# A change to a kernel

A Trainium2 kernel in raw Bass. Each change is traced through the code before it is run; then its result is given, and at the end why.

## The inputs

The reference program's inputs, by name, type and shape:

~~~text
L0_attn_x: float32 [4, 1024, 128]
L0_attn_Uq: float32 [8, 16, 32]
L0_attn_Vq: float32 [8, 32, 16]
L0_attn_bq: float32 [8, 16]
L0_attn_Uk: float32 [8, 16, 32]
L0_attn_Vk: float32 [8, 32, 16]
L0_attn_bk: float32 [8, 16]
L0_attn_Uv: float32 [8, 16, 32]
L0_attn_Vv: float32 [8, 32, 16]
L0_attn_bv: float32 [8, 16]
L0_ffn_ln_w: float32 [128]
L0_ffn_ln_b: float32 [128]
L0_ffn_router_w: float32 [128, 8]
L0_ffn_gate_w: float32 [8, 128, 256]
L0_ffn_up_w: float32 [8, 128, 256]
L0_ffn_down_w: float32 [8, 256, 128]
L0_ffn_sh_gate: float32 [128, 256]
L0_ffn_sh_up: float32 [128, 256]
L0_ffn_sh_down: float32 [256, 128]
~~~

## The kernel

This version passes the check below. Parts that the changes do not touch are left out, as marked.

~~~python
import concourse.bass as bass
from concourse import mybir
from contextlib import ExitStack
def build_kernel(nc, x, UqT, Vq, bq, UkT, Vk, bk, UvT, Vv, bv, ln_w, ln_b, router_w,
                 gate_w, up_w, down_w, sh_gate, sh_up, sh_down, out):
    F32, BF16 = mybir.dt.float32, mybir.dt.bfloat16
    I32, U32 = mybir.dt.int32, mybir.dt.uint32
    ALU, ACT, AX = mybir.AluOpType, mybir.ActivationFunctionType, mybir.AxisListType
    ds = bass.ds
    nc.disable_value_cache = True
    P = 128
    B, S, D = x.shape
    H, R, DH = Vq.shape
    E, _, I = gate_w.shape
    NT, TB = B * S // P, S // P
    CH = 512
    TC = CH // P
    NCH = B * S // CH
    HG = 4
    G = H // HG
    IC = I // P
    NS = -(-(B * S + E * (P - 1)) // P)
    EPS, SCALE = 1e-5, float(DH) ** -0.5
    Q_PART = (0, 0, 0, 1, 1, 2)
    K_PART = (0, 1, 2, 0, 1, 0)
    NPART, NSLOT = 3, len(Q_PART)
    KR = NSLOT * DH
    KM = KR + NPART
    VM = 32
    UPB = G * 2 * TB
    QUADS = HG * TB * 2 // 4
    LEAD = 5
    ROW = D + 2
# ... lines 34 to 40 left out
    NPRE, NTB = len(PRE_AT), len(TILE_AT)
    NBT = -(-(NS - NPRE) // NTB)
    NS = NPRE + NBT * NTB
# ... lines 44 to 53 left out
    split_scr = nc.dram_tensor("split_scr", [2, NPART, D, B * S], BF16, kind="Internal").ap()
# ... lines 55 to 59 left out
    with ctx:
        def sb(name, shape, dt=F32):
            return ctx.enter_context(nc.sbuf_tensor(name, shape, dt))
        def sem(name):
            return ctx.enter_context(nc.semaphore(name))
        QS = sb("QS", [P, 2, H, S], BF16)
        KS = sb("KS", [P, 2, H, S], BF16)
        VALL = sb("VALL", [P, NT, H, DH + 1])
        RES = sb("RES", [P, NT, D])
        ZALL = sb("ZALL", [P, NT, ROW])
        XFT = sb("XFT", [P, B * S])
        U1 = sb("U1", [P, 7168])
        XN = U1[:, 0:1024].rearrange("p (s t d) -> p s t d", s=2, t=TC)
        XNT = U1[:, 1024:2048].rearrange("p (s n) -> p s n", s=2)
        QF = U1[:, 2048:4096].rearrange("p (s k n) -> p s k n", s=2, k=2)
        PARTS = U1[:, 4096:7168].bitcast(BF16).rearrange("p (s k a n) -> p s k a n", s=2, k=2, a=NPART)
        TH = U1[:, 0:1024].rearrange("p (c n) -> p c n", c=IC)
        HID = U1[:, 1024:3072].rearrange("p (s c n) -> p s c n", s=2, c=IC)
# ... lines 78 to 81 left out
        INC = U1[:, 3328:3584].rearrange("p (e t) -> p e t", e=E)
        PR = U1[:, 0:4096].rearrange("p (s j n) -> p s j n", s=4, j=2)
        VST = U1[:, 4096:6144].rearrange("p (g t j m) -> p g t j m", g=G, t=TB, j=HG)
        OSB = U1[:, 6144:6656]
# ... lines 86 to 93 stand in the diff
        XS = U2[:, 2304:2304 + 2 * ROW].rearrange("p (s n) -> p s n", s=2)
        XET = U2[:, 1792:2048].rearrange("p (s n) -> p s n", s=2)
        OTM = U2[:, 1536:1792].rearrange("p (t h d) -> p t h d", t=TC, h=HG)
        YS = U2[:, 2048:2304].rearrange("p (s n) -> p s n", s=2)
        WGU = sb("WGU", [P, E, 2 * I])
        WD = sb("WD", [P, E, IC, D])
        SHGU = sb("SHGU", [P, 2 * I])
        SHD = sb("SHD", [P, IC, D])
        RW = sb("RW", [P, E])
# ... lines 103 to 106 left out
        LNC = sb("LNC", [P, 2])
        BVR = sb("BVR", [P, D])
        IDF = sb("IDF", [P, P])
        IDB = sb("IDB", [P, P], BF16)
# ... lines 111 to 119 stand in the diff
        OH = sb("OH", [P, NT, E])
        SCO = sb("SCO", [P, 2, NT])
        ZER = sb("ZER", [P, E * NT])
        CNT = sb("CNT", [P, E])
# ... lines 124 to 135 left out
        PS = ctx.enter_context(nc.psum_tensor("PS", [P, 8, CH], F32))
        x_in = [sem(f"x_in{s}") for s in range(2)]
        w_in, w2_in, w3_in, consts = sem("w_in"), sem("w2_in"), sem("w3_in"), sem("consts")
        fac_bd, wqkv_ps, wqkv_ready = sem("fac_bd"), sem("wqkv_ps"), sem("wqkv_ready")
# ... lines 140 to 146 stand in the diff
        parts_out = [sem(f"parts_out{s}") for s in range(2)]
        stack_in = sem("stack_in")
        sh_gu, sh_th, sh_h, sh_y, sh_add = (sem(n) for n in ("sh_gu", "sh_th", "sh_h", "sh_y", "sh_add"))
        mxl_done, tanh_done, score_done, oh_done, rank_ps, place_done = (sem(n) for n in (
            "mxl_done", "tanh_done", "score_done", "oh_done", "rank_ps", "place_done"))
        tile_expert = sem("tile_expert")
        zero_out, scat_out = sem("zero_out"), sem("scat_out")
        xs_in = [sem(f"xs_in{s}") for s in range(2)]
        ys_out = [sem(f"ys_out{s}") for s in range(2)]
        tile_th, tile_h = sem("tile_th"), sem("tile_h")
        yg_in, routed_add = sem("yg_in"), sem("routed_add")
        a_ps, a_max, nm_done, nm_in = (sem(n) for n in ("a_ps", "a_max", "nm_done", "nm_in"))
        misc_ps, misc_read = sem("misc_ps"), sem("misc_read")
        s_ps, p_done, pv_done, o_ev, o_done = (sem(n) for n in ("s_ps", "p_done", "pv_done", "o_ev", "o_done"))
# ... lines 161 to 164 left out
        N_STACK = 2 * NSLOT
        FREE = 1
        A_FREE = 2
        def misc(b, ix):
            return ix if b is None else b * len(BAT_IX) + (len(PRE_IX) + ix)
        def tile(b, k):
            return k if b is None else b * NTB + (NPRE + k)
        def tile_pair(b, k):
            return k // 2 if b is None else b * (NTB // 2) + (NPRE + k) // 2
        GATE, UP = slice(0, IC), slice(IC, 2 * IC)
        class Steps:
            def __init__(self, eng, s):
                self.eng, self.sem, self.n, self.off = eng, s, 0, 0
            def done(self, ins):
                self.n += 1
                ins.then_inc(self.sem, 1)
                self.eng.wait_ge(self.sem, self.off + self.n)
            def enter(self, i, k):
                self.off, self.mark, self.k = i * k, self.n, k
            def leave(self, times):
                assert self.n - self.mark == self.k, self.n - self.mark
                self.n, self.off = self.mark + self.k * times, 0
        def quads_of(u):
# ... lines 188 to 195 stand in the diff
            load_x(0, 0)
            load_x(0, 1)
            for k, (u, v) in enumerate(((UqT, Vq), (UkT, Vk), (UvT, Vv))):
                sp.dma_start(FAC[:, k, 0, :, :], v.rearrange("(g h) r d -> (h r) g d", g=G)).then_inc(w_in, 16)
                sp.dma_start(FAC[:, k, 1, :, :], u.rearrange("(g h) r d -> (h r) g d", g=G)).then_inc(w_in, 16)
            for k, t in enumerate((bq, bk)):
                sp.dma_start(BQK[:, k:k + 1], t.rearrange("h (d o) -> (h d) o", o=1)).then_inc(w_in, 16)
            sp.dma_start(BVR[:, :], bv.rearrange("h d -> (h d)").partition_broadcast(P)).then_inc(w_in, 16)
            for k, t in enumerate((ln_w, ln_b)):
                sp.dma_start(LNC[:, k:k + 1], t.rearrange("(d o) -> d o", o=1)).then_inc(w_in, 16)
            sp.dma_start(RW[:, :], router_w).then_inc(w_in, 16)
            for b in range(1, B):
                for s in range(2):
                    sp.wait_ge(x_in[s], 16 * b)
                    load_x(b, s)
            sp.wait_ge(consts, 1)
            sp.dma_start(slot_x.rearrange("(p a) d -> p a d", p=P),
# ... lines 213 to 242 stand in the diff
                for kind, k in use.values():
                    if kind == "gu":
                        sp.wait_ge(misc_read, misc(b, ix[kind, k] + 1))
                        load_rows(b, k + 2)
                    if kind == "yx" and (b is not None or k):
                        sp.wait_ge(misc_read, misc(b, ix[kind, k] + 1))
                        sp.dma_start(slot_y[ds(tile(b, k - 1) * P, P), :], YS[:, (k - 1) % 2, :]).then_inc(ys_out[(k - 1) % 2], 16)
                    if kind == "nm":
                        sp.wait_ge(misc_read, misc(b, ix[kind, k] + 1))
                        g, par = k % 2, 0 if b is None else (b + k // 2) % 2
                        for a in range(NPART):
                            sp.dma_start(QS[KR + a:KR + a + 1, par, g * HG:(g + 1) * HG, :],
                                         NMT[a * HG:(a + 1) * HG, :]).then_inc(nm_in, 16)
            sp.wait_ge(scat_out, 16 * NT)
            load_rows(None, 0)
            load_rows(None, 1)
# ... lines 259 to 265 stand in the diff
            sp.wait_ge(routed_add, 2)
# ... lines 267 to 281 stand in the diff
            nc.gpsimd.memset(NHALF[:, :], -0.5)
            nc.gpsimd.memset(IDB[:, :], 0.0)
            o.done(nc.gpsimd.memset(ONE[:, :], 1.0))
            for m in (IDF, IDB):
# ... lines 286 to 293 left out
            o.done(nc.gpsimd.affine_select(out=mask, in_=mask, compare_op=ALU.is_ge, fill=0.0, base=R - 1,
                                           pattern=[[R, HG], [0, DH]], channel_multiplier=-1))
            NF = 6 * G
            pool.wait_ge(w_in, 16 * N_W)
            nc.gpsimd.tensor_tensor(FACBD[:, :, :, :, :, :].rearrange("p k f g j d -> p (k f g) j d"),
# ... lines 299 to 322 stand in the diff
                           allow_small_or_imprecise_dtypes=True)
            nc.gpsimd.iota(TIDX[:, :, :], pattern=[[1, NS], [0, E]], base=0, channel_multiplier=0,
                           allow_small_or_imprecise_dtypes=True).then_inc(consts, 1)
            pool.wait_ge(place_done, 1)
            pool.wait_ge(zero_out, 16)
            for t in range(NT):
# ... lines 329 to 336 stand in the diff
                                      VALL[:, ds(b * TB, TB), g * HG:(g + 1) * HG, :]).then_inc(vst_done, 1)
            stage_v(0, 0)
# ... lines 339 to 349 stand in the diff
                    pool.indirect_dma_start(out=ZALL[:, t, 0:D], out_offset=None, in_=slot_y[:, :],
                                            in_offset=bass.IndirectOffsetOnAxis(ap=DSTI[:, t:t + 1], axis=0)).then_inc(yg_in, 16)
            def add(t0, t1):
# ... lines 353 to 396 stand in the diff
                    s = (k or 0) % 2
                    if kind in ("yx", "gu", "ht", "nm"):
# ... lines 399 to 405 stand in the diff
                    if kind == "gu":
                        nc.scalar.activation(THR[:, s, :], PS[:, 7, 0:I], ACT.Tanh, scale=XS[:, s, D:D + 1]).then_inc(tile_th, 1)
                    if kind == "ht":
# ... lines 409 to 423 stand in the diff
                exp(b, 0, 0)
                exp(b, 0, 1)
                for u in range(UPB):
# ... lines 427 to 431 left out
                    if u + 1 < UPB:
                        exp(b, u + 1, 1)
# ... lines 434 to 441 stand in the diff
            batch(B - 1, END_USE, END_IX)
# ... lines 443 to 457 stand in the diff
                nc.vector.tensor_scalar(RSTD[:, s, :], MV[:, s, :, 1], EPS, None, ALU.add).then_inc(var_done, 1)
            def normalize(src, dst, s):
                for j in range(TC):
                    last = nc.vector.tensor_scalar(dst(j), src(j), MV[:, s, j, 0:1], RSTD[:, s, j:j + 1],
                                                   ALU.subtract, ALU.mult)
                return last
            dve.wait_ge(wqkv_ps, 1)
            for g in range(G):
                half = slice(g * HG * DH, (g + 1) * HG * DH)
# ... lines 467 to 504 stand in the diff
            dve.wait_ge(mxl_done, 1)
            o.done(nc.vector.tensor_tensor(OH[:, :, :], LG[:, :, :], per_t(MXL[:, :]), ALU.is_equal))
            o.done(nc.vector.tensor_tensor(OH[:, :, :], OH[:, :, :], PREF[:, :, :], ALU.mult))
# ... lines 508 to 534 left out
            o.done(nc.vector.tensor_tensor(TIDX[:, :, :], TIDX[:, :, :],
                                           ENDT[:, :].unsqueeze(1).to_broadcast([P, NS, E]), ALU.is_ge))
            o.done(nc.vector.tensor_reduce(TEF[:, :], TIDX[:, :, :], AX.X, ALU.add))
            nc.vector.tensor_scalar(TEI[:, :], TEF[:, :], float(E - 1), None, ALU.min).then_inc(tile_expert, 1)
# ... lines 539 to 581 stand in the diff
                    part = NMP[:, slot, :, a, :]
                    ins = nc.vector.tensor_copy(part, rest)
                    if a < NPART - 1:
                        o.done(ins)
                        o.done(nc.vector.tensor_tensor(rest, rest, part, ALU.subtract))
                ins.then_inc(nm_done, 1)
            def tile_hidden(b, k):
# ... lines 589 to 591 left out
                nc.vector.scalar_tensor_tensor(HR[:, s, :], HR[:, s, :], XS[:, s, D + 1:D + 2], PS[:, 7, I:2 * I], ALU.mult,
                                               ALU.mult).then_inc(misc_read, 1)
            def output(b, j, ix):
                g, qh = divmod(j, 2)
# ... lines 596 to 600 left out
                nc.vector.tensor_tensor(OTM[:, :, :, :], o_t[:, :, :, 0:DH],
                                        REC[:, :, :].unsqueeze(3).to_broadcast([P, TC, HG, DH]), ALU.mult).then_inc(misc_read, 1)
                dve.wait_ge(misc_read, misc(b, ix["out", j] + 1))
                dst = RES[:, ds(b * TB + qh * TC, TC), g * HG * DH:(g + 1) * HG * DH]
                nc.vector.tensor_tensor(dst, dst, OTM[:, :, :, :].rearrange("p t h d -> p t (h d)"),
                                        ALU.add).then_inc(o_done, 1)
            def batch(b, last, use, ix, tile_at):
                for n in range(4 * UPB):
# ... lines 609 to 611 left out
                    if kind == "gu":
                        tile_hidden(b, k)
# ... lines 614 to 620 stand in the diff
                kind, k = PRE_USE.get(n - HID_AFTER, (None, None))
                if kind == "gu":
                    tile_hidden(None, k)
            for b in range(B - 1):
                batch(b, False, BAT_USE, BAT_IX, TILE_AT)
            batch(B - 1, True, END_USE, END_IX, ())
# ... lines 627 to 634 stand in the diff
                for g in range(G):
                    last = mm(PS[g * GD:(g + 1) * GD, 0, k * GD:(k + 1) * GD],
                              FACBD[:, k, 0, g].rearrange("p j d -> p (j d)"),
                              FACBD[:, k, 1, g].rearrange("p j d -> p (j d)"), start=True, stop=True)
# ... lines 639 to 708 stand in the diff
                if ahead % 2 == 0 and j == 0:
                    pe.wait_ge(stack_in, b * (16 * N_STACK) + (ahead // 2 + 1) * (16 * N_STACK))
                par = 0 if b is None else (b + ahead // 2) % 2
# ... lines 712 to 716 left out
            def write_misc(b, use, ix, n):
# ... lines 718 to 723 left out
                if kind == "yx":
# ... lines 725 to 730 left out
                    last = nc.tensor.transpose(PS[:, 7, D:D + P], XS[:, s, 0:D], IDF[:, :])
                if kind == "gu":
                    mm(PS[:, 7, :], XET[:, s, :], WGU[:, experts[tile(b, k)], :], start=True, stop=True).then_inc(misc_ps, 1)
                    load_expert(tile(b, k) + 1)
                    return
                if kind == "ht":
                    for i in range(IC):
                        last = nc.tensor.transpose(PS[:, 7, i * P:(i + 1) * P], HR[:, s, i * P:(i + 1) * P], IDF[:, :])
                if kind == "nm":
                    pe.wait_ge(nm_done, (0 if b is None else b * 2) + (k + 1))
                    rows = PS[0:NPART * HG, 7, :].bitcast(BF16)
                    for t in range(TB):
# ... lines 743 to 756 stand in the diff
                    head = g * HG + 2 * hp + j
                    last = mm(PS[:, 2 * hp + j, :], KS[0:KM, b % 2, head, kt * P:(kt + 1) * P],
                              QS[0:KM, b % 2, head, qh * CH:(qh + 1) * CH], start=True, stop=True)
                last.then_inc(s_ps, 1)
            def values(b, u, part):
# ... lines 762 to 769 stand in the diff
                for j in range(HG):
                    last = mm(PS[j * VM:(j + 1) * VM, 6, q], VST[:, g, kt, j, :], PR[:, (u % 2) * 2 + j // 2, j % 2, q],
                              start=(kt == 0 and part == 0), stop=(kt == TB - 1 and part == 1))
                if part == 1:
                    last.then_inc(pv_done, 1)
            def batch(b, last, use, ix):
                scores(b, 0, 0)
                scores(b, 0, 1)
                for u in range(UPB):
                    for gap in range(4):
# ... lines 780 to 784 left out
                        if not last or n + 4 * (QUADS + LEAD) < 8 * QUADS:
                            block(b, n)
# ... lines 787 to 793 stand in the diff
            for n in range(PRE_GAPS):
# ... lines 795 to 822 left out
~~~

## The check

Each version is built for the chip and then run in the instruction-level simulator with its race detector on. The run must end, and the outputs must be finite and agree with the reference within bounds. A version can fail by a data race, a semaphore race, a deadlock, NaN or inf, wrong values, a read of memory that it has not written, or a refusal by the build. The simulator fills memory that was never written with NaN and refuses most reads of bytes that still belong to an earlier tile.

## Change 1, to the kernel above

~~~diff
--- before.py
+++ after.py
@@ -86,8 +86,6 @@
         U2 = sb("U2", [P, 2308 + 256])
         FACBD = U2[:, 0:6 * G * HG * DH].rearrange(
             "p (k f g j d) -> p k f g j d", k=3, f=2, g=G, j=HG)
-        ZS = U2[:, 0:1024].rearrange("p (s t d) -> p s t d", s=2, t=TC)
-        XTS = U2[:, 1024:2048].rearrange("p (s n) -> p s n", s=2)
         THR = U2[:, 0:512].rearrange("p (s n) -> p s n", s=2)
         HR = U2[:, 512:1024].rearrange("p (s n) -> p s n", s=2)
         HRT = U2[:, 1024:1536].rearrange("p (s n) -> p s n", s=2)
@@ -111,9 +109,9 @@
         TRI = sb("TRI", [P, P])
         ONE = sb("ONE", [P, P])
         ONEB = sb("ONEB", [NPART, P], BF16)
-        ST = sb("ST", [P, 2, TC, 6])
-        MV = sb("MV", [P, 2, TC, 2])
-        RSTD = sb("RSTD", [P, 2, TC])
+        ST = sb("ST", [P, 4, TC, 6])
+        MV = sb("MV", [P, 4, TC, 2])
+        RSTD = sb("RSTD", [P, 4, TC])
         NHALF = sb("NHALF", [P, TC])
         LG = sb("LG", [P, NT, E])
         MXL = sb("MXL", [P, NT])
@@ -140,7 +138,7 @@
         var_done, rstd_done = sem("var_done"), sem("rstd_done")
         dve_past, pool_past = sem("dve_past"), sem("pool_past")
         dve_steps, pool_steps = sem("dve_steps"), sem("pool_steps")
-        xn_done, z_done, zcopy_done, res_done = (sem(n) for n in ("xn_done", "z_done", "zcopy_done", "res_done"))
+        xn_done, z_done, res_done = (sem(n) for n in ("xn_done", "z_done", "res_done"))
         xnT_ps, xnT_ev, qkv_ps, qk_ev, v_ev = (sem(n) for n in ("xnT_ps", "xnT_ev", "qkv_ps", "qk_ev", "v_ev"))
         zT_ps, xfT_ev, lg_ps = (sem(n) for n in ("zT_ps", "xfT_ev", "lg_ps"))
         rest_done, part1_done, parts_done = sem("rest_done"), sem("part1_done"), sem("parts_done")
@@ -188,8 +186,6 @@
             return divmod(u + QUADS + LEAD, QUADS)
         @block.sync
         def _(sp):
-            for s in parts_out + ys_out + [nm_in]:
-                sp.sem_inc(s, FREE)
             def load_x(b, s):
                 t = ds(b * (2 * TC) + s * TC, TC)
                 sp.dma_start(RES[:, t, :], x_t[:, t, :]).then_inc(x_in[s], 16)
@@ -213,30 +209,32 @@
                          ZER[:, 0:ROW].unsqueeze(1).to_broadcast([P, NS + 2, ROW])).then_inc(zero_out, 16)
             sp.dma_start(KS[KR:KM, :, :, :].rearrange("p a h t -> p (a h t)").rearrange("p (n m) -> p n m", m=P),
                          ONEB[:, :].unsqueeze(1).to_broadcast([NPART, 2 * H * S // P, P])).then_inc(ones_in, 16)
-            with sp.Fori(0, B) as b:
-                for s in range(2):
-                    sp.wait_ge(parts_done, b * 2 + (s + 1 + FREE))
-                    for k in range(2):
-                        sp.dma_start(split_scr[k, :, :, ds(b * S + s * CH, CH)].rearrange("a p n -> p a n"),
-                                     PARTS[:, s, k]).then_inc(parts_out[s], 16)
             def load_stack(b, par):
                 for slot in range(NSLOT):
                     rows = slice(slot * DH, (slot + 1) * DH)
                     for k, (T, part) in enumerate(((QS, Q_PART), (KS, K_PART))):
                         src = split_scr[k, part[slot], :, ds(b * S, S)].rearrange("(h d) t -> d h t", h=H)
                         sp.dma_start(T[rows, par, :, :], src).then_inc(stack_in, 16)
-            for s in range(2):
-                sp.wait_ge(parts_out[s], 16 * 2 * B + FREE)
-            load_stack(0, 0)
-            sp.dma_start(SHGU[:, 0:I], sh_gate).then_inc(w2_in, 16)
-            sp.dma_start(SHGU[:, I:2 * I], sh_up).then_inc(w2_in, 16)
-            sp.dma_start(SHD[:, :, :], sh_down.rearrange("(c p) d -> p c d", p=P)).then_inc(w2_in, 16)
+            for b in range(B):
+                for s in range(2):
+                    sp.wait_ge(parts_done, b * 2 + s + 1)
+                    for k in range(2):
+                        sp.dma_start(split_scr[k, :, :, b * S + s * CH:b * S + (s + 1) * CH].rearrange("a p n -> p a n"),
+                                     PARTS[:, s, k]).then_inc(parts_out[s], 16)
+                for s in range(2):
+                    sp.wait_ge(parts_out[s], 32 * (b + 1))
+                if b == 1:
+                    sp.wait_ge(stack_in, 16 * N_STACK)
+                if b < 2:
+                    load_stack(b, b)
+                if b == 0:
+                    sp.dma_start(SHGU[:, 0:I], sh_gate).then_inc(w2_in, 16)
+                    sp.dma_start(SHGU[:, I:2 * I], sh_up).then_inc(w2_in, 16)
+                    sp.dma_start(SHD[:, :, :], sh_down.rearrange("(c p) d -> p c d", p=P)).then_inc(w2_in, 16)
             sp.dma_start(WGU[:, :, 0:I], gate_w.rearrange("e d i -> d e i")).then_inc(w3_in, 16)
             sp.dma_start(WGU[:, :, I:2 * I], up_w.rearrange("e d i -> d e i")).then_inc(w3_in, 16)
             for c in range(IC):
                 sp.dma_start(WD[:, :, c, :], down_w[:, c * P:(c + 1) * P, :].rearrange("e p d -> p e d")).then_inc(w3_in, 16)
-            sp.wait_ge(stack_in, 16 * N_STACK)
-            load_stack(1, 1)
             def load_rows(b, k):
                 sp.dma_start(XS[:, k % 2, :], slot_x[ds(tile(b, k) * P, P), :]).then_inc(xs_in[k % 2], 16)
             def follow(b, use, ix):
@@ -259,7 +257,7 @@
             follow(None, PRE_USE, PRE_IX)
             with sp.Fori(0, B - 2) as b:
                 follow(b, BAT_USE, BAT_IX)
-                sp.wait_ge(pv_done, b * UPB + (UPB + FREE))
+                sp.wait_ge(pv_done, b * UPB + (UPB))
                 load_stack(b + 2, b % 2)
             follow(B - 2, BAT_USE, BAT_IX)
             follow(B - 1, END_USE, END_IX)
@@ -267,15 +265,13 @@
             for b in range(B - 1):
                 sp.dma_start(out_t[:, b * TB:(b + 1) * TB, :], RES[:, b * TB:(b + 1) * TB, :]).then_inc(out_stored, 16)
             for qh in range(2):
-                sp.wait_ge(o_done, (B - 1) * 4 + 3 + qh + FREE)
+                sp.wait_ge(o_done, (B - 1) * 4 + 3 + qh)
                 t = slice((B - 1) * TB + qh * TC, (B - 1) * TB + (qh + 1) * TC)
                 sp.dma_start(out_t[:, t, :], RES[:, t, :]).then_inc(out_stored, 16)
             sp.wait_ge(out_stored, 16 * (B + 1))
         @block.gpsimd
         def _(pool):
             o = Steps(pool, pool_steps)
-            for s in (parts_done, res_done, zcopy_done):
-                pool.sem_inc(s, FREE)
             nc.gpsimd.memset(ZER[:, :], 0.0)
             nc.gpsimd.memset(ONEB[:, :], 1.0).then_inc(consts, 1)
             nc.gpsimd.memset(IDF[:, :], 0.0)
@@ -299,24 +295,24 @@
                                     FAC[:, :].rearrange("p k f g d -> p (k f g) d").unsqueeze(2).to_broadcast([P, NF, HG, DH]),
                                     mask.unsqueeze(1).to_broadcast([P, NF, HG, DH]), ALU.mult).then_inc(fac_bd, 1)
             nc.gpsimd.memset(VALL[:, :, :, DH:DH + 1], 1.0)
-            with pool.Fori(0, B) as b:
-                for k in range(4):
-                    pool.wait_ge(var_done, b * 4 + (k + 1))
-                    nc.gpsimd.tensor_tensor(RSTD[:, k % 2, :], RSTD[:, k % 2, :], NHALF[:, :], ALU.pow).then_inc(rstd_done, 1)
-                for s in range(2):
-                    t = ds(b * TB + s * TC, TC)
-                    pool.wait_ge(xn_done, b * 2 + (s + 1))
-                    nc.gpsimd.tensor_tensor(RES[:, t, :], RES[:, t, :], XN[:, s], ALU.add).then_inc(res_done, 1)
-                for s in range(2):
-                    t = ds(b * TB + s * TC, TC)
-                    pool.wait_ge(z_done, b * 2 + (s + 1))
-                    pool.sem_inc(pool_past, 1)
-                    nc.gpsimd.tensor_copy(ZALL[:, t, 0:D], ZS[:, s]).then_inc(zcopy_done, 1)
-                for s in range(2):
-                    pool.wait_ge(part1_done, b * 2 + (s + 1))
+            def root(v, slot):
+                pool.wait_ge(var_done, v + 1)
+                nc.gpsimd.tensor_tensor(RSTD[:, slot, :], RSTD[:, slot, :], NHALF[:, :], ALU.pow).then_inc(rstd_done, 1)
+            root(0, 0)
+            for n in range(NCH + 1):
+                if n + 1 < NCH:
+                    root(2 * n + 1, (n + 1) % 2)
+                if n < NCH:
+                    root(2 * n + (2 if n + 1 < NCH else 1), 2 + n % 2)
+                    t = slice(n * TC, (n + 1) * TC)
+                    pool.wait_ge(xn_done, n + 1)
+                    nc.gpsimd.tensor_tensor(RES[:, t, :], RES[:, t, :], XN[:, n % 2], ALU.add).then_inc(res_done, 1)
+                if n:
+                    s = (n - 1) % 2
+                    pool.wait_ge(part1_done, n)
                     nc.gpsimd.tensor_tensor(PARTS[:, s, :, 2, :], QF[:, s], PARTS[:, s, :, 1, :],
                                             ALU.subtract).then_inc(parts_done, 1)
-            pool.wait_ge(parts_done, NCH + FREE)
+            pool.wait_ge(parts_done, NCH)
             nc.gpsimd.iota(PREF[:, :, :], pattern=[[0, NT], [-1, E]], base=E, channel_multiplier=0,
                            allow_small_or_imprecise_dtypes=True)
             nc.gpsimd.iota(T128[:, :, :], pattern=[[0, E], [P, NT]], base=0, channel_multiplier=0,
@@ -329,8 +325,8 @@
                 pool.indirect_dma_start(out=slot_x[:, :], out_offset=bass.IndirectOffsetOnAxis(ap=DSTI[:, t:t + 1], axis=0),
                                         in_=ZALL[:, t, :], in_offset=None).then_inc(scat_out, 16)
             for s in range(2):
-                pool.wait_ge(parts_out[s], 16 * 2 * B + FREE)
-            pool.wait_ge(v_ev, NCH + FREE)
+                pool.wait_ge(parts_out[s], 16 * 2 * B)
+            pool.wait_ge(v_ev, NCH)
             o.done(nc.gpsimd.memset(U1[:, 4096:6144], 0.0))
             def stage_v(b, g):
                 nc.gpsimd.tensor_copy(VST[:, g, :, :, 0:DH + 1],
@@ -339,11 +335,11 @@
             stage_v(0, 1)
             with pool.Fori(0, B - 1) as b:
                 for g in range(G):
-                    pool.wait_ge(pv_done, b * UPB + ((g + 1) * (UPB // G) + FREE))
+                    pool.wait_ge(pv_done, b * UPB + ((g + 1) * (UPB // G)))
                     pool.sem_inc(pool_past, 1)
                     stage_v(b + 1, g)
             for s in range(2):
-                pool.wait_ge(ys_out[s], 16 * (NS // 2) + FREE)
+                pool.wait_ge(ys_out[s], 16 * (NS // 2))
             pool.wait_ge(scat_out, 16 * NT)
             def gather(t0, t1):
                 for t in range(t0, t1):
@@ -353,44 +349,45 @@
                 nc.gpsimd.tensor_tensor(RES[:, t0:t1, :], RES[:, t0:t1, :], ZALL[:, t0:t1, 0:D], ALU.add).then_inc(routed_add, 1)
             gather(NT - TB, NT)
             pool.wait_ge(yg_in, 16 * TB)
-            pool.wait_ge(sh_add, NCH + FREE)
+            pool.wait_ge(sh_add, NCH)
             add(NT - TB, NT)
             gather(0, NT - TB)
             pool.wait_ge(yg_in, 16 * NT)
-            pool.wait_ge(o_done, 4 * (B - 1) + FREE)
+            pool.wait_ge(o_done, 4 * (B - 1))
             add(0, NT - TB)
         @block.scalar
         def _(act):
             act.wait_ge(consts, 1)
             nc.scalar.activation(REC[:, 0, 0:1], ZER[:, 0:1], ACT.Exp)
-            act.sem_inc(qk_ev, FREE)
-            act.sem_inc(o_ev, FREE)
             act.wait_ge(w_in, 16 * N_W)
-            with act.Fori(0, B) as b:
-                for s in range(2):
-                    act.wait_ge(xnT_ps, b * 2 + (s + 1 + FREE))
+            for n in range(NCH + 1):
+                s, z = n % 2, (n - 1) % 2
+                if n < NCH:
+                    act.wait_ge(xnT_ps, n + 1)
+                    if n >= 2:
+                        act.wait_ge(qkv_ps, n - 1)
                     nc.scalar.activation(XNT[:, s, :], PS[:, 0, :], ACT.Copy).then_inc(xnT_ev, 1)
-                    act.wait_ge(qkv_ps, b * 2 + (s + 1))
-                    act.wait_ge(parts_done, b * 2 + FREE)
-                    act.wait_ge(parts_out[s], b * 32 + FREE)
+                if n:
+                    act.wait_ge(rest_done, n)
+                    nc.scalar.activation(PARTS[:, z, :, 1, :], QF[:, z], ACT.Copy).then_inc(part1_done, 1)
+                if n < NCH:
+                    act.wait_ge(qkv_ps, n + 1)
+                    if n >= 2:
+                        act.wait_ge(parts_done, n - 1)
+                        act.wait_ge(parts_out[s], 32 * (n // 2))
                     for k in range(2):
                         nc.scalar.activation(QF[:, s, k, :], PS[:, 2 + k, :], ACT.Identity, bias=BQK[:, k:k + 1])
                         last = nc.scalar.activation(PARTS[:, s, k, 0, :], PS[:, 2 + k, :], ACT.Identity, bias=BQK[:, k:k + 1])
                     last.then_inc(qk_ev, 1)
-                for s in range(2):
-                    act.wait_ge(rest_done, b * 2 + (s + 1))
-                    nc.scalar.activation(PARTS[:, s, :, 1, :], QF[:, s], ACT.Copy).then_inc(part1_done, 1)
-                    act.wait_ge(zT_ps, b * 2 + (s + 1 + FREE))
-                    act.wait_ge(lg_ps, b * 2 + FREE)
-                    affine = dict(bias=LNC[:, 1:2], scale=LNC[:, 0:1])
-                    nc.scalar.activation(XTS[:, s, :], PS[:, 1, :], ACT.Identity, **affine)
-                    nc.scalar.activation(XFT[:, ds(b * S + s * CH, CH)], PS[:, 1, :], ACT.Identity, **affine).then_inc(xfT_ev, 1)
+                if n:
+                    act.wait_ge(zT_ps, n)
+                    nc.scalar.activation(XFT[:, (n - 1) * CH:n * CH], PS[:, 1, :], ACT.Identity, bias=LNC[:, 1:2],
+                                         scale=LNC[:, 0:1]).then_inc(xfT_ev, 1)
             act.wait_ge(mxl_done, 1)
             nc.scalar.activation(SCO[:, 0, :], MXL[:, :], ACT.Tanh, scale=0.5).then_inc(tanh_done, 1)
-            with act.Fori(0, HG) as h:
-                for s in range(2):
-                    act.wait_ge(sh_gu, h * 2 + (s + 1))
-                    nc.scalar.activation(TH[:, :, :], PS[:, GATE, :], ACT.Tanh, scale=0.5).then_inc(sh_th, 1)
+            for k in range(NCH * IC):
+                act.wait_ge(sh_gu, k + 1)
+                nc.scalar.activation(TH[:, k % IC, :], PS[:, k % IC, :], ACT.Tanh, scale=0.5).then_inc(sh_th, 1)
             def read_misc(b, use, ix, gaps):
                 for n in gaps:
                     kind, k = use.get(n, (None, None))
@@ -399,7 +396,8 @@
                         act.wait_ge(misc_ps, misc(b, ix[kind, k] + 1))
                     if kind == "yx":
                         if b is not None or k:
-                            act.wait_ge(ys_out[1 - s], tile_pair(b, k - 1) * 16 + FREE)
+                            if tile(b, k) >= 3:
+                                act.wait_ge(ys_out[1 - s], (tile(b, k) - 1) // 2 * 16)
                             nc.scalar.activation(YS[:, 1 - s, :], PS[:, 7, 0:D], ACT.Copy)
                         nc.scalar.activation(XET[:, s, :], PS[:, 7, D:D + P], ACT.Identity, bias=LNC[:, 1:2],
                                              scale=LNC[:, 0:1]).then_inc(misc_read, 1)
@@ -409,15 +407,17 @@
                         nc.scalar.activation(HRT[:, s, :], PS[:, 7, 0:I], ACT.Copy).then_inc(misc_read, 1)
                     if kind == "nm":
                         if b is not None:
-                            act.wait_ge(nm_in, b * (2 * 16 * NPART) + (k * (16 * NPART) + FREE))
+                            act.wait_ge(nm_in, b * (2 * 16 * NPART) + (k * (16 * NPART)))
                         nc.scalar.activation(NMT[:, :], PS[0:NPART * HG, 7, :].bitcast(BF16), ACT.Copy).then_inc(misc_read, 1)
             def o_evacuate(b, j):
-                act.wait_ge(pv_done, b * UPB + ((j + 1) * TB + FREE))
-                act.wait_ge(o_done, b * 4 + (j + FREE))
+                act.wait_ge(pv_done, b * UPB + ((j + 1) * TB))
+                if b * 4 + j:
+                    act.wait_ge(o_done, b * 4 + j)
                 nc.scalar.activation(OSB[:, :], PS[:, 6, :], ACT.Copy).then_inc(o_ev, 1)
             def exp(b, u, hp):
                 act.wait_ge(s_ps, b * (2 * UPB) + (u * 2 + hp + 1))
-                act.wait_ge(pv_done, b * UPB + (max(u - 1, 0) + FREE))
+                if b * UPB + u >= 2:
+                    act.wait_ge(pv_done, b * UPB + u - 1)
                 nc.scalar.activation(PR[:, (u % 2) * 2 + hp], PS[:, 2 * hp:2 * hp + 2, :], ACT.Exp,
                                      scale=SCALE).then_inc(p_done, 1)
             def batch(b, use, ix):
@@ -434,8 +434,8 @@
                     read_misc(b, use, ix, (4 * u + 2, 4 * u + 3))
                 o_evacuate(b, 2 * G - 1)
             for s in range(2):
-                act.wait_ge(parts_out[s], 16 * 2 * B + FREE)
-            act.wait_ge(sh_add, NCH + FREE)
+                act.wait_ge(parts_out[s], 16 * 2 * B)
+            act.wait_ge(sh_add, NCH)
             read_misc(None, PRE_USE, PRE_IX, range(PRE_GAPS))
             for b in range(B - 1):
                 batch(b, BAT_USE, BAT_IX)
@@ -443,15 +443,11 @@
         @block.vector
         def _(dve):
             o = Steps(dve, dve_steps)
-            dve.sem_inc(a_max, A_FREE)
-            for s in (v_ev, sh_h, sh_add, o_done):
-                dve.sem_inc(s, FREE)
             o.done(nc.vector.memset(WQKV[:, :, :], 0.0))
             def moments(src, s):
                 for j in range(TC):
                     last = nc.vector.bn_stats(ST[:, s, j, :], src(j))
                 o.done(last)
-                dve.sem_inc(dve_past, 1)
                 for j in range(TC):
                     last = nc.vector.bn_aggr(MV[:, s, j, :], ST[:, s, j, :])
                 o.done(last)
@@ -467,38 +463,39 @@
                 last = nc.vector.tensor_copy(WQKV[half, :, half],
                                              PS[half, 0, 0:3 * HG * DH].rearrange("p (k d) -> p k d", k=3))
             last.then_inc(wqkv_ready, 1)
-            with dve.Fori(0, B) as b:
-                o.enter(b, 8)
-                x_tile = lambda s: lambda j: RES[:, b * TB + (s * TC + j), :]
-                xn_tile = lambda s: lambda j: XN[:, s, j, :]
-                for s in range(2):
-                    dve.wait_ge(x_in[s], b * 16 + 16)
-                    moments(x_tile(s), s)
-                for s in range(2):
-                    dve.wait_ge(rstd_done, b * 4 + (s + 1))
-                    dve.wait_ge(xnT_ps, b * 2 + FREE)
-                    dve.wait_ge(res_done, b * 2 + FREE)
-                    normalize(x_tile(s), xn_tile(s), s).then_inc(xn_done, 1)
-                    dve.wait_ge(xn_done, b * 2 + (s + 1))
-                    moments(xn_tile(s), s)
-                for s in range(2):
-                    dve.wait_ge(rstd_done, b * 4 + (2 + s + 1))
-                    dve.wait_ge(zT_ps, b * 2 + FREE)
-                    dve.wait_ge(zcopy_done, b * 2 + FREE)
-                    normalize(xn_tile(s), lambda j: ZS[:, s, j, :], s).then_inc(z_done, 1)
-                for s in range(2):
-                    dve.wait_ge(qk_ev, b * 2 + (s + 1 + FREE))
-                    nc.vector.tensor_tensor(QF[:, s], QF[:, s], PARTS[:, s, :, 0, :], ALU.subtract).then_inc(rest_done, 1)
-                    dve.wait_ge(qkv_ps, b * 2 + (s + 1))
+            x_tile = lambda c: lambda j: RES[:, c * TC + j, :]
+            xn_tile = lambda c: lambda j: XN[:, c % 2, j, :]
+            def x_moments(c):
+                dve.wait_ge(x_in[c % 2], 16 * (c // 2 + 1))
+                moments(x_tile(c), c % 2)
+            x_moments(0)
+            for n in range(NCH + 1):
+                z = n - 1
+                if n + 1 < NCH:
+                    x_moments(n + 1)
+                if n < NCH:
+                    dve.wait_ge(rstd_done, 2 * n if n else 1)
+                    if n >= 2:
+                        dve.wait_ge(xnT_ps, n - 1)
+                        dve.wait_ge(res_done, n - 1)
+                        dve.wait_ge(z_done, n - 1)
+                    normalize(x_tile(n), xn_tile(n), n % 2).then_inc(xn_done, 1)
+                    dve.wait_ge(xn_done, n + 1)
+                    moments(xn_tile(n), 2 + n % 2)
+                if n:
+                    dve.wait_ge(qk_ev, z + 1)
+                    nc.vector.tensor_tensor(QF[:, z % 2], QF[:, z % 2], PARTS[:, z % 2, :, 0, :], ALU.subtract).then_inc(rest_done, 1)
+                    dve.wait_ge(rstd_done, min(2 * z + 3, 2 * NCH))
+                    normalize(xn_tile(z), lambda j: ZALL[:, z * TC + j, 0:D], 2 + z % 2).then_inc(z_done, 1)
+                    dve.wait_ge(qkv_ps, z + 1)
                     for j in range(TC):
                         last = nc.vector.tensor_tensor(
-                            VALL[:, b * TB + (s * TC + j), :, 0:DH],
-                            PS[:, 4 + s, j * D:(j + 1) * D].rearrange("p (h d) -> p h d", h=H),
+                            VALL[:, z * TC + j, :, 0:DH],
+                            PS[:, 4 + z % 2, j * D:(j + 1) * D].rearrange("p (h d) -> p h d", h=H),
                             BVR[:, :].rearrange("p (h d) -> p h d", h=H), ALU.add)
                     last.then_inc(v_ev, 1)
-                o.leave(B)
             per_t = lambda v: v.unsqueeze(2).to_broadcast([P, NT, E])
-            dve.wait_ge(lg_ps, NCH + FREE)
+            dve.wait_ge(lg_ps, NCH)
             dve.wait_ge(consts, 3)
             o.done(nc.vector.tensor_copy(LG[:, :, :], PS[:, 6, 0:NT * E].rearrange("p (t e) -> p t e", t=NT)))
             nc.vector.tensor_reduce(MXL[:, :], LG[:, :, :], AX.X, ALU.max).then_inc(mxl_done, 1)
@@ -539,43 +536,42 @@
             def row_max(first, slot, row, j):
                 dve.wait_ge(a_ps, first + (j + 1))
                 nc.vector.tensor_reduce(MXP[:, slot, row, j % 2:j % 2 + 1], PS[:, 4 + j % 2, :], AX.X, ALU.max).then_inc(a_max, 1)
-            dve.wait_ge(res_done, NCH + FREE)
-            with dve.Fori(0, HG) as h:
-                o.enter(h, 2)
-                def hidden(s):
-                    dve.wait_ge(sh_th, h * 2 + (s + 1))
-                    dve.wait_ge(sh_y, h * 2 + FREE)
-                    o.done(nc.vector.scalar_tensor_tensor(HID[:, s, :, :], TH[:, :, :], 1.0, PS[:, GATE, :], ALU.add, ALU.mult))
-                    nc.vector.scalar_tensor_tensor(HID[:, s, :, :], HID[:, s, :, :], 0.5, PS[:, UP, :], ALU.mult,
-                                                   ALU.mult).then_inc(sh_h, 1)
-                def add_shared(s):
-                    dve.wait_ge(sh_y, h * 2 + (s + 1 + FREE))
-                    t = ds(h * (2 * TC) + s * TC, TC)
-                    nc.vector.tensor_tensor(RES[:, t, :], RES[:, t, :], PS[:, 6 + s, :].rearrange("p (t d) -> p t d", t=TC),
-                                            ALU.add).then_inc(sh_add, 1)
+            dve.wait_ge(res_done, NCH)
+            JC = 4 * QUADS // NCH
+            def hidden(c, i):
+                dve.wait_ge(sh_th, c * IC + i + 1)
+                if c >= 2:
+                    dve.wait_ge(sh_y, c - 1)
+                o.done(nc.vector.scalar_tensor_tensor(HID[:, c % 2, i, :], TH[:, i, :], 1.0, PS[:, i, :], ALU.add, ALU.mult))
+                nc.vector.scalar_tensor_tensor(HID[:, c % 2, i, :], HID[:, c % 2, i, :], 0.5, PS[:, IC + i, :], ALU.mult,
+                                               ALU.mult).then_inc(sh_h, 1)
+            def add_shared(c):
+                dve.wait_ge(sh_y, c + 1)
+                t = slice(c * TC, (c + 1) * TC)
+                nc.vector.tensor_tensor(RES[:, t, :], RES[:, t, :], PS[:, 6 + c % 2, :].rearrange("p (t d) -> p t d", t=TC),
+                                        ALU.add).then_inc(sh_add, 1)
+            for c in range(NCH):
                 def maxima(j0, j1):
-                    for j in range(j0, j1):
-                        row_max(h * (4 * QUADS // HG), 0, ds(h * TB + j // 2, 1), j)
-                maxima(0, 4)
-                hidden(0)
-                maxima(4, 10)
-                hidden(1)
-                maxima(10, 12)
-                add_shared(0)
-                maxima(12, 14)
-                add_shared(1)
-                maxima(14, 16)
-                o.leave(HG)
+                    for j in range(c * JC + j0, c * JC + j1):
+                        row_max(0, 0, j // 2, j)
+                maxima(0, 2)
+                hidden(c, 0)
+                maxima(2, 4)
+                hidden(c, 1)
+                maxima(4, JC)
+                if c:
+                    add_shared(c - 1)
+            add_shared(NCH - 1)
             def block(b, n):
                 ahead, j = divmod(n + 4 * (QUADS + LEAD), 4 * QUADS) if b is not None else (1, n)
                 first = (0 if b is None else b * (8 * QUADS)) + ahead * (4 * QUADS)
                 row_max(first, ahead % 2, j // 2, j)
                 if j == 4 * QUADS - 1:
-                    finalize(b * 2 + ahead, ahead % 2, False)
-            def finalize(i, slot, first):
-                dve.wait_ge(a_max, i * (4 * QUADS) + (4 * QUADS + A_FREE))
-                if not first:
-                    dve.wait_ge(nm_in, (i - 1) * (16 * NPART) + FREE)
+                    finalize(b * 2 + ahead, ahead % 2)
+            def finalize(i, slot):
+                dve.wait_ge(a_max, (i + 1) * (4 * QUADS))
+                if i >= 2:
+                    dve.wait_ge(nm_in, (i - 1) * (16 * NPART))
                 o.done(nc.vector.tensor_reduce(NMF[:, slot, :], MXP[:, slot, :, :], AX.X, ALU.max, negate=True))
                 rest = NMF[:, slot, :].rearrange("p (h t) -> p t h", h=HG)
                 for a in range(NPART):
@@ -614,7 +610,7 @@
                     if kind == "out":
                         output(b, k, ix)
                 output(b, 2 * G - 1, ix)
-            finalize(0, 0, True)
+            finalize(0, 0)
             for n in range(PRE_GAPS):
                 if n < 4 * LEAD:
                     block(None, n)
@@ -627,8 +623,6 @@
         @block.tensor
         def _(pe):
             mm = nc.tensor.matmul
-            for s in (xnT_ps, zT_ps, lg_ps, sh_y, pv_done):
-                pe.sem_inc(s, FREE)
             pe.wait_ge(fac_bd, 1)
             GD = HG * DH
             for k in range(3):
@@ -639,70 +633,83 @@
             last.then_inc(wqkv_ps, 1)
             pe.wait_ge(consts, 2)
             pe.wait_ge(wqkv_ready, 1)
-            with pe.Fori(0, B) as b:
-                for s in range(2):
-                    pe.wait_ge(xn_done, b * 2 + (s + 1))
+            def logits(c):
+                pe.wait_ge(xfT_ev, c + 1)
+                for t in range(c * TC, (c + 1) * TC):
+                    last = mm(PS[:, 6, t * E:(t + 1) * E], XFT[:, t * P:(t + 1) * P], RW[:, :], start=True, stop=True)
+                last.then_inc(lg_ps, 1)
+            for n in range(NCH + 1):
+                s, z = n % 2, n - 1
+                if n < NCH:
+                    pe.wait_ge(xn_done, n + 1)
+                    if n:
+                        pe.wait_ge(xnT_ev, n)
                     for j in range(TC):
                         last = nc.tensor.transpose(PS[:, 0, j * P:(j + 1) * P], XN[:, s, j, :], IDF[:, :])
                     last.then_inc(xnT_ps, 1)
-                    pe.wait_ge(xnT_ev, b * 2 + (s + 1))
-                    pe.wait_ge(qk_ev, b * 2 + (s + FREE))
-                    pe.wait_ge(v_ev, b * 2 + FREE)
+                if n >= 2:
+                    logits(n - 2)
+                if n < NCH:
+                    pe.wait_ge(xnT_ev, n + 1)
+                    if n:
+                        pe.wait_ge(qk_ev, n)
+                    if n >= 2:
+                        pe.wait_ge(v_ev, n - 1)
                     for k in range(2):
                         mm(PS[:, 2 + k, :], WQKV[:, k, :], XNT[:, s, :], start=True, stop=True)
                     for j in range(TC):
                         last = mm(PS[:, 4 + s, j * D:(j + 1) * D], XNT[:, s, j * P:(j + 1) * P], WQKV[:, 2, :],
                                   start=True, stop=True)
                     last.then_inc(qkv_ps, 1)
-                for s in range(2):
-                    pe.wait_ge(z_done, b * 2 + (s + 1))
+                if n:
+                    pe.wait_ge(z_done, n)
+                    if n >= 2:
+                        pe.wait_ge(xfT_ev, n - 1)
                     for j in range(TC):
-                        last = nc.tensor.transpose(PS[:, 1, j * P:(j + 1) * P], ZS[:, s, j, :], IDF[:, :])
+                        last = nc.tensor.transpose(PS[:, 1, j * P:(j + 1) * P], ZALL[:, z * TC + j, 0:D], IDF[:, :])
                     last.then_inc(zT_ps, 1)
-                    pe.wait_ge(xfT_ev, b * 2 + (s + 1))
-                    for j in range(TC):
-                        last = mm(PS[:, 6, ds(b * (TB * E) + (s * TC + j) * E, E)], XTS[:, s, j * P:(j + 1) * P], RW[:, :],
-                                  start=True, stop=True)
-                    last.then_inc(lg_ps, 1)
+            logits(NCH - 1)
             pe.wait_ge(oh_done, 1)
             hot = OH[:, :, :].rearrange("p t e -> p (t e)")
             mm(PS[:, 6, 0:NT * E], TRI[:, :], hot, start=True, stop=True)
             mm(PS[:, 7, 0:NT * E], ONE[:, :], hot, start=True, stop=True).then_inc(rank_ps, 1)
             def block_of_scores(par, head, j, first):
                 qt, kh = j // 2 % TB, j % 2
-                pe.wait_ge(a_max, first + (j - 1 + A_FREE))
+                if first + j >= 2:
+                    pe.wait_ge(a_max, first + j - 1)
                 mm(PS[:, 4 + kh, :], QS[0:KR, par, head, qt * P:(qt + 1) * P],
                    KS[0:KR, par, head, kh * CH:(kh + 1) * CH], start=True, stop=True).then_inc(a_ps, 1)
             pe.wait_ge(w2_in, 16 * N_W2)
             pe.wait_ge(place_done, 1)
             pe.wait_ge(stack_in, 16 * N_STACK)
-            with pe.Fori(0, HG) as h:
-                def scores_of_head(j0, j1):
-                    for j in range(j0, j1):
-                        block_of_scores(0, h, j, h * (4 * QUADS // HG))
-                def gate_up(s, j0):
-                    pe.wait_ge(sh_h, h * 2 + (s + FREE))
-                    for j in range(2 * IC):
-                        last = mm(PS[:, j, :], SHGU[:, j * P:(j + 1) * P], XFT[:, ds(h * (2 * CH) + s * CH, CH)],
-                                  start=True, stop=True)
-                        if j == 2 * IC - 1:
-                            last.then_inc(sh_gu, 1)
-                        scores_of_head(j0 + j, j0 + j + 1)
-                def down(s):
-                    pe.wait_ge(sh_h, h * 2 + (s + 1 + FREE))
-                    pe.wait_ge(sh_add, h * 2 + FREE)
-                    for j in range(TC):
-                        for i in range(IC):
-                            last = mm(PS[:, 6 + s, j * D:(j + 1) * D], HID[:, s, i, j * P:(j + 1) * P], SHD[:, i, :],
-                                      start=(i == 0), stop=(i == IC - 1))
-                    last.then_inc(sh_y, 1)
-                gate_up(0, 0)
-                scores_of_head(4, 6)
-                gate_up(1, 6)
-                down(0)
-                scores_of_head(10, 14)
-                down(1)
-                scores_of_head(14, 16)
+            JC = 4 * QUADS // NCH
+            def gate_up(c, i):
+                if c:
+                    pe.wait_ge(sh_h, (c - 1) * IC + i + 1)
+                for j in (i, IC + i):
+                    last = mm(PS[:, j, :], SHGU[:, j * P:(j + 1) * P], XFT[:, c * CH:(c + 1) * CH], start=True, stop=True)
+                last.then_inc(sh_gu, 1)
+            def down(c):
+                pe.wait_ge(sh_h, (c + 1) * IC)
+                if c >= 2:
+                    pe.wait_ge(sh_add, c - 1)
+                for j in range(TC):
+                    for i in range(IC):
+                        last = mm(PS[:, 6 + c % 2, j * D:(j + 1) * D], HID[:, c % 2, i, j * P:(j + 1) * P], SHD[:, i, :],
+                                  start=(i == 0), stop=(i == IC - 1))
+                last.then_inc(sh_y, 1)
+            for c in range(NCH):
+                def score_blocks(j0, j1):
+                    for j in range(c * JC + j0, c * JC + j1):
+                        block_of_scores(0, j // (2 * TB), j, 0)
+                gate_up(c, 0)
+                score_blocks(0, 2)
+                gate_up(c, 1)
+                score_blocks(2, 4)
+                if c:
+                    down(c - 1)
+                score_blocks(4, JC)
+            down(NCH - 1)
             def block(b, n):
                 ahead, j = divmod(n + 4 * (QUADS + LEAD), 4 * QUADS) if b is not None else (1, n)
                 first = (0 if b is None else b * (8 * QUADS)) + ahead * (4 * QUADS)
@@ -743,14 +750,14 @@
                         last = nc.tensor.transpose(rows[:, t * P:(t + 1) * P],
                                                    NMP[:, k % 2, t].rearrange("p a h -> p (a h)"), IDB[:, :])
                 if kind == "out":
-                    pe.wait_ge(o_ev, b * 4 + (k + 1 + FREE))
+                    pe.wait_ge(o_ev, b * 4 + (k + 1))
                     for t in range(TC):
                         last = nc.tensor.transpose(PS[:, 7, t * P:(t + 1) * P], OSB[:, t * P:(t + 1) * P], IDF[:, :])
                 last.then_inc(misc_ps, 1)
             def scores(b, u, hp):
                 g, qh, kt = u // (2 * TB), u // TB % 2, u % TB
                 if qh == 0 and kt == 0 and hp == 0:
-                    pe.wait_ge(nm_in, b * (2 * 16 * NPART) + ((g + 1) * (16 * NPART) + FREE))
+                    pe.wait_ge(nm_in, b * (2 * 16 * NPART) + ((g + 1) * (16 * NPART)))
                 if u:
                     pe.wait_ge(p_done, b * (2 * UPB) + (2 * u + hp - 1))
                 for j in range(2):
@@ -762,8 +769,8 @@
                 g, qh, kt = u // (2 * TB), u // TB % 2, u % TB
                 q = slice(part * (CH // 2), (part + 1) * (CH // 2))
                 if part == 0:
-                    if kt == 0:
-                        pe.wait_ge(o_ev, b * 4 + (u // TB + FREE))
+                    if kt == 0 and b * 4 + u // TB:
+                        pe.wait_ge(o_ev, b * 4 + u // TB)
                     if kt == 0 and qh == 0:
                         pe.wait_ge(vst_done, b * G + (g + 1))
                     pe.wait_ge(p_done, b * (2 * UPB) + (2 * u + 2))
@@ -787,7 +794,7 @@
                         write_misc(b, use, ix, n)
                 write_misc(b, use, ix, OUT_AT[-1])
             pe.wait_ge(ones_in, 16)
-            pe.wait_ge(sh_add, NCH + FREE)
+            pe.wait_ge(sh_add, NCH)
             pe.wait_ge(tile_expert, 1)
             pe.wait_ge(w3_in, 16 * N_W3)
             load_expert(0)
~~~

### Trace

1. Hunks in order.
- U2: `ZS` and `XTS` go.
- `ST`, `MV`, `RSTD` go from 2 to 4 slots.
- Semaphore `zcopy_done` goes. Every printed `sem_inc(…, FREE)`, the one of `A_FREE`, and the `dve_past` inc go.
- SP: the parts loop becomes static, `load_stack(0)` and `load_stack(1)` move inside it, and `follow`'s pv_done and o_done waits lose FREE.
- Pool: `root` and a skewed loop over NCH+1 trips.
- ACT: the same skew, one TH half per step, conditional waits in `yx`, `o_evacuate` and `exp`.
- DVE: skewed loop, z written straight to `ZALL`, `hidden(c, i)`, `finalize` without `first`.
- PE: skewed loop, `logits` reading XFT, shared expert per chunk, waits without FREE.

2. Constants. `HG` = 4 trips of two chunks covered the tokens before, so NCH = 8, B = 4, TB = 8, TC = 4. QUADS = 16, UPB = 32, IC = 2. The slots add 192 + 64 + 32 = 288 bytes per partition. Several buffers are in left-out lines, so a total cannot be formed.

3. Do var_done and rstd_done indices match the slots? DVE produces x0, x1, xn0, x2, xn1, …, x7, xn6, xn7. Pool runs `root(0,0)`; n=0: `root(1,1)`, `root(2,2)`; n=1: `root(3,0)`, `root(4,3)`; n=6: `root(13,1)`, `root(14,2)`; n=7: `root(15,3)`. `x_moments(c)` uses slot c%2 and xn moments use 2+n%2, so each pow hits the right slot. DVE waits `2 * n if n else 1`: x3 is root 5, the sixth, and 6 is waited. The z normalise waits `min(2 * z + 3, 2 * NCH)`: z=0 needs root 2, count 3; z=6 gives 15 for root 14; z=7 gives 16 for root 15. All match.

4. Are statistics overwritten early? At trip n, `x_moments(n + 1)` writes slot (n+1)%2, last read by normalising x(n-1), closed by `dve.wait_ge(xn_done, n + 1)` of the previous trip. Slot 2+n%2 was last read for z=n-2, covered by `dve.wait_ge(z_done, n - 1)`. Same-engine read-after-write in `moments` still goes through `o.done`, which now counts with off = 0 and no loop.

5. XN[n%2] reuse at n=2: the readers of chunk 0 are the PE transpose (`xnT_ps` ≥ 1), the Pool add (`res_done` ≥ 1) and the z normalise (`z_done` ≥ 1). All three are waited. XNT[s]: ACT waits `qkv_ps, n - 1`, chunk n-2 consumed. QF[s]: `parts_done, n - 1` means Pool finished chunk n-2. PARTS[s]: `parts_out[s], 32 * (n // 2)`; at n=2 and n=3 that is 32, both DMAs of b=0, and b=1's cannot be issued before parts_done 3 or 4. The full sum is waited, so sharing one semaphore between two DMAs is harmless.

6. PSUM in the first phase. Bank 0: transposes wait `xnT_ev, n`. Banks 2 and 3: `qk_ev, n`. Banks 4+s: `v_ev, n - 1`; DVE reads chunk n-1 in the other bank. Bank 1: `xfT_ev, n - 1` before chunk n-1's transposes. Bank 6 collects logits with start=True on disjoint columns; the Trainium skill's PSUM page says this clears bits, not data, and nothing accumulates there. DVE reads it at lg_ps 8.

7. Is there a cycle in the skew? Middle trip n=3. DVE: x4 moments, rstd 6 (Pool trip 2, first root), normalise x3, then qk_ev 3 (ACT trip 2). ACT trip 2 wants xnT_ps 3, rest_done 2 (DVE trip 2), qkv_ps 3, parts_done 1, and zT_ps 2, which PE emits at the end of its trip 2. PE trip 2 needs xfT_ev 1, xnT_ev 3, qk_ev 2, v_ev 1, z_done 2, all from trips at or before 2. In PE trip 3, `logits(1)` needs xfT_ev 2, ACT trip 2's last act. Pool trip 3 waits part1_done 3, emitted by ACT trip 3 after DVE's rest 3. Trip 8: ACT rest_done 8, DVE qkv_ps 8, PE z_done 8, then `logits(7)` with xfT_ev 8. It drains.

8. ZALL. DVE writes columns 0:D; PE reads them after z_done; the scatter waits place_done, later on DVE; gathers come much later. XFT as lhsT is fp32 like the former XTS, written before xfT_ev. FACBD shares U2 with later buffers only.

9. Does an early `load_stack(0, 0)` hurt? split_scr columns of b are written and waited at `32 * (b + 1)` for both s first. `load_stack(1, 1)` waits stack_in 192, keeping PE's wait unambiguous. But parts_out for all chunks no longer precedes stack_in, so is U1 safe? TH (0:1024) overlays XN, and Pool's chunk-7 add reads XN[1] after rstd 16. ACT's TH write follows sh_gu, PE's place_done, and DVE's `consts, 3`, which Pool's TIDX iota raises after `parts_done, NCH`, behind that add. Each Pool core keeps its own order, per the Trainium skill's GPSIMD page. HID (1024:3072) comes after the same wait. VST, PR and OSB still wait for `16 * 2 * B` = 128 or sh_add.

10. Shared expert. `gate_up(c, i)` writes banks i and 2+i after sh_h (c-1)·2+i+1, when `hidden(c-1, i)` has read them and TH[i]. c=0 is covered by place_done, behind DVE's qk_ev 8 and lg_ps 8. TH[k%2] with sh_gu k+1 agrees with sh_th c·2+i+1. HID[c%2]: `sh_y, c - 1` is `down(c-2)`. `down(c)` waits sh_h (c+1)·2 and, from c=2, sh_add c-1, freeing bank 6+c%2. Banks 6 and 7 before were read by DVE ahead of place_done.

11. Scores there: JC = 8, j runs 0..63, head j//16, rows j//2 = 0..31, bank 4+j%2. PE waits a_max j-1, so block j-2 is reduced. Order at c=1: gate_up(1,0), blocks 8, 9, gate_up(1,1), 10, 11, down(0), 12..15; DVE: maxima 8, 9, hidden(1,0), 10, 11, hidden(1,1), 12..15, add_shared(0). down(0) needs sh_h 2, already past. At c=3, down(2) wants sh_add 1, from DVE's c=1. The last pair ends with down(7) and add_shared(7). No block.

12. Conditional waits. `exp` at b=1, u=0 now waits 31 rather than all 32 units: PR slot 0 was last read by unit 30, done at 31, so it suffices. `yx`: tile 3 waits 16, equal to tile_pair(k-1)·16; tiles 1 and 2 needed 0. `finalize`: i=1 formerly waited a trivially true value; i=2 waits 48. On PE, `if first + j >= 2` and `b * 4 + u // TB` need a plain integer b; its calling loop is left out, though `experts[tile(b, k)]` indexes with it. ACT and DVE use `range`. The SP and Pool Fori bodies contain no such test.

13. Leftover FREE: every printed wait on a seeded semaphore lost its offset. Left-out lines were not touched and are not guessed at. The `dve_past` spacer has no printed waiter.

14. Weighing: no fault stands. The riskiest new access is ACT's TH write over XN without the former all-parts gate, closed by `dve.wait_ge(consts, 3)` behind Pool's `parts_done, NCH`. Residual risk lies in SBUF space and unseen lines. The forecast is a pass.

Verdict before the run: it passes the check (chance of passing: 85 in 100).

### Result

The version passed the check.

## Why change 1 passed

A near version failed with a data race:

~~~text
RaceCondition: Single-core race (core 0)
WRITE(U1) without proper synchronization with prior op READ(U1) which is DVE instruction #213, but this WRITE is only synchronized with DVE instructions through #210.
Prior Instruction I-2844 : DVE TensorScalarPtr wait:S[rstd_done]>=13 out=[dt.float32@ZALL_set+2600:[[4160, 128], [1, 128]]] in=[dt.float32@U1_set+512:[[7168, 128], [1, 128]], dt.float32@MV_set+24:[[32, 128], [1, 1]], dt.float32@RSTD_set+12:[[16, 128], [1, 1]]] op0=AluOpType.subtract reverse0=False op1=AluOpType.mult reverse1=False apply_transpose=False is_tensor_scalar_addr=False is_scalar_tensor_tensor=False is_tensor_tensor_scan=False negate_second_output=False 
[cut]
~~~

From that version to this one:

~~~diff
--- before.py
+++ after.py
@@ -479,4 +479,5 @@
                         dve.wait_ge(xnT_ps, n - 1)
                         dve.wait_ge(res_done, n - 1)
+                        dve.wait_ge(z_done, n - 1)
                     normalize(x_tile(n), xn_tile(n), n % 2).then_inc(xn_done, 1)
                     dve.wait_ge(xn_done, n + 1)
~~~

The tight place is the reuse of `XN[:, n % 2]` in the skewed DVE loop. Trip n normalises chunk n into the slot that chunk n-2's z normalise reads late in trip n-1. `dve.wait_ge(z_done, n - 1)` waits for exactly that read.

The near version lacks only this line. Its message names the reader: `ZALL_set+2600` is 20 rows of 130, so z = 5. `U1_set+512` is `XN` slot 1, and `MV_set+24` and `RSTD_set+12` are slot 3. That read is issued in trip 6. The writer is not named; likely it is chunk 7's normalise in trip 7. Its remaining waits, `rstd_done` 14, `xnT_ps` 6 and `res_done` 6, prove nothing about z = 5.

In trips 2 to 6, `x_moments(n + 1)` stands between the read and the write, and its `o.done` waits on later DVE instructions. Trip 7 has no such call because `n + 1 < NCH` fails. This likely explains why the report lands on z = 5. With the line, trip 7 waits `z_done` 6.

The rule comes from the message and the one-line repair: DVE program order alone does not order a write behind an earlier DVE read; a completion wait or an explicit drain must cover it. The Trainium skill measures same-engine read-after-write.

On a chip. No chip run of this version is shown, and a pass in the simulator leaves that open.

The trace in hindsight. The forecast was right. Step 5 decided it, listing `z_done` ≥ 1 among the waits for chunk 0; step 4 credits the same line for the statistics slots. Neither says that trip 7 depends on it alone.

Step 5 is false in "The readers of chunk 0 are the PE transpose … the Pool add … and the z normalise. All three are waited": `moments(xn_tile(n), …)` is a fourth reader, through `bn_stats`, closed by `o.done(last)`.

Step 1 is false in "`follow`'s pv_done and o_done waits": `follow` has neither. The `pv_done` wait stands after the `follow` call in SP's `Fori`, and the `o_done` wait stands in the final output loop. Nothing in the forecast rests on this.

Step 14 ranks the `TH` overlay as riskiest; the near run points to `XN` reuse.

Steps 9 and 10 rest on left-out lines for the `place_done` increment, and step 12 for PE's calling loop. The pass settles for the simulator the doubts over SBUF space and that loop.

To carry over. When a loop is skewed so that a slot is rewritten by the engine that last read it, check the first and last trips for a completion wait covering that read, since a conditional block that supplied one in middle trips may be absent there.
